# A change to a kernel

A Trainium2 kernel in raw Bass. Each change is traced through the code before it is run; then its result is given, and at the end why.

## The kernel

This version passes the check below. Parts that the changes do not touch are left out, as marked.

~~~python
from contextlib import ExitStack
import numpy as np
import concourse.bass as bass
from concourse import mybir
P = 128
F32 = mybir.dt.float32
F32R = mybir.dt.float32r
ALU = mybir.AluOpType
ACT = mybir.ActivationFunctionType
AX_X = mybir.AxisListType.X
BANK = 512
EPS = 1e-5
# ... lines 13 to 17 left out
    def after(self, instruction, by=1):
        instruction.then_inc(self.sem, by)
        self.value += by
        return self.sem, self.value
def wait(engine, *events):
    for event in events:
        if event is not None:
            engine.wait_ge(*event)
# ... lines 26 to 28 left out
    def sbuf(self, name, shape, dtype=F32):
        return self.stack.enter_context(self.nc.sbuf_tensor(self.prefix + name, shape, dtype))
    def psum(self, name, shape):
        return self.stack.enter_context(self.nc.psum_tensor(self.prefix + name, shape, F32))
    def semaphore(self, name):
        return Counted(self.stack.enter_context(self.nc.semaphore(self.prefix + name)))
def newton_rsqrt(dve, done, out, guess, value, tmp):
    wait(dve, done.after(dve.tensor_tensor(tmp, guess, guess, ALU.mult)))
    wait(dve, done.after(dve.tensor_tensor(tmp, tmp, value, ALU.mult)))
    wait(dve, done.after(dve.tensor_scalar(tmp, tmp, -0.5, 1.5, ALU.mult, ALU.add)))
# ... lines 39 to 41 left out
def mamba_phase(nc, t, x1_dram, bc_dram, mv1, wsum):
    B, L, D = t["x"].shape
    TT = L // 2
    KD = D // P
    DI = t["W_out"].shape[0]
    M = DI // P
    R = t["W_dt"].shape[0]
    N = t["A_log"].shape[1]
    Q = N // 4
    TAPS = t["conv_w"].shape[1]
    DA = 2
    PAIRS = M // 2
    SLOTS = 4 * PAIRS
    assert TT <= P and 2 * L <= BANK and R + 2 * N <= P
    pe, act, dve, pool, sp = nc.tensor, nc.scalar, nc.vector, nc.gpsimd, nc.sync
    with ExitStack() as stack:
        mem = Memory(nc, stack, "a_")
# ... lines 59 to 68 left out
        ident = mem.sbuf("ident", [P, P])
        log_small = mem.sbuf("log_small", [P, 1])
        series_bias = mem.sbuf("series_bias", [P, 1])
        xt = [mem.sbuf(f"xt{i}", [TT, 2, D]) for i in range(3)]
        h = mem.sbuf("h", [TT, 2, D])
        stats = mem.sbuf("stats", [TT, 2, 6])
# ... lines 75 to 81 left out
        hT = mem.sbuf("hT", [P, KD, L])
# ... lines 83 to 95 left out
        S = {n: mem.semaphore(n) for n in (
            "w", "xin0", "xin1", "xin2", "xout0", "xout1", "xout2", "piece0", "piece1", "bcst", "bc0", "bc1", "bc2", "bc3",
            "const", "dve", "act", "pool", "work", "y_ps",
            "dA", "dbx", "u", "scan", "hc", "evac", "xs_done", "zs_done")}
# ... lines 100 to 102 left out
        for dst, src in (
            (w_out[:], t["W_out"].rearrange("(m p) d -> p m d", p=P)),
            (w_x[:], t["W_x"].rearrange("(m p) r -> p m r", p=P)),
            (w_dt[:], t["W_dt"]),
            (a_neg[:], t["A_log"].rearrange("(m p) n -> p m n", p=P)),
            (norm_w[:], t["norm_w"]), (conv_w[:], t["conv_w"].rearrange("(m p) k -> p m k", p=P)),
# ... lines 109 to 115 left out
        S["const"].after(dve.tensor_scalar(a_neg[:], a_neg[:], -1.0, None, ALU.mult))
# ... lines 117 to 123 left out
        for engine in (pe, act, dve, pool):
            wait(engine, weights, consts)
        ev = {}
        def got(*key):
            assert key in ev or min(key[1:]) < 0, key
            return ev.get(key)
        def load_x(b):
            wait(sp, got("x1_stored", b - 3))
            ev["x", b] = S[f"xin{b % 3}"].after(
                sp.dma_start(xt[b % 3][:], t["x"][b].rearrange("(i p) d -> p i d", p=TT)), 16)
        def row_stats(b):
            wait(dve, got("x", b))
            for i in range(2):
                e = S["dve"].after(dve.bn_stats(stats[:, i, :], xt[b % 3][:, i, :]))
            wait(dve, e)
            for i in range(2):
                e = S["dve"].after(dve.bn_aggr(mv[:, i, :], stats[:, i, :]))
            wait(dve, e)
            e = S["dve"].after(dve.tensor_scalar(squares[:, 0, :], mv[:, :, 1], EPS, None, ALU.add))
            wait(dve, e)
            e = S["dve"].after(dve.reciprocal(ntmp[:, 0, :], squares[:, 0, :]))
            wait(dve, e)
            e = S["dve"].after(dve.tensor_tensor(ntmp[:, 1, :], ntmp[:, 0, :], mv[:, :, 1], ALU.mult))
            wait(dve, e)
            ev["squares", b] = S["dve"].after(dve.tensor_scalar(squares[:, 1, :], ntmp[:, 1, :], EPS, None, ALU.add))
# ... lines 149 to 165 left out
                ev["res", b] = S["dve"].after(dve.tensor_scalar(
                    xt[b % 3][:, i, :], xt[b % 3][:, i, :], gain[:, 0, i:i + 1], gain[:, 1, i:i + 1],
                    ALU.mult, ALU.subtract))
        freed = [None] * 6
        turn = [0]
        def next_bank():
            bank = turn[0] % 6
            turn[0] += 1
            wait(pe, freed[bank])
            return bank
        def transpose_h(b):
            wait(pe, got("h", b))
            for half in range(2):
                bank = ev["hT_bank", b, half] = next_bank()
                for k in range(2 * half, 2 * half + 2):
                    for i in range(2):
                        col = (k % 2) * L + i * TT
                        mm = pe.transpose(work[:, bank, col:col + TT], h[:, i, k * P:(k + 1) * P], ident[0:TT, 0:TT])
                ev["hT_ps", b, half] = ev["hT_read", b] = S["work"].after(mm)
        def scale_hT(b):
            for k in range(KD):
                bank = ev["hT_bank", b, k // 2]
                wait(dve, got("hT_ps", b, k // 2), got("part", b - 1, 1))
                ev["hT", b] = freed[bank] = S["dve"].after(dve.tensor_scalar(
                    hT[:, k, :], work[:, bank, (k % 2) * L:(k % 2 + 1) * L], norm_w[:, k:k + 1], None, ALU.mult))
        def project(b, name, pair):
            first = 2 * pair + (M if name == "z_ps" else 0)
            wait(pe, got("hT", b))
# ... lines 194 to 225 left out
        def silus(b):
            wait(act, *(got("conv", b, p) for p in range(PAIRS)), got("z", b), got("dbx_all", b - 2))
# ... lines 228 to 230 left out
        def x_dbl(b):
            wait(pe, got("xs", b))
            bank = ev["xd_bank", b] = next_bank()
            for m in range(M):
                mm = pe.matmul(work[0:R + 2 * N, bank, 0:L], w_x[:, m, :], xs[b % 2][:, m, :],
                               start=(m == 0), stop=(m == M - 1))
            ev["xd_ps", b] = S["work"].after(mm)
        def keep_xd(b):
            bank = ev["xd_bank", b]
            wait(dve, got("xd_ps", b), got("dt_ps", b - 1, PAIRS - 1), got("bc_stored", b - 1))
            ev["xd", b] = freed[bank] = S["dve"].after(dve.tensor_copy(xd[:], work[0:R + 2 * N, bank, 0:L]))
            wait(sp, ev["xd", b])
            ev["bc_stored", b] = S["bcst"].after(sp.dma_start(bc_dram[b], xd[R:R + 2 * N, :]), 16)
        def spread_bc(b, q):
            wait(sp, got("bc_stored", b), got("hc", b * SLOTS + q - 4))
            for dst, row in ((bmat[q], q * Q), (cmat[q], N + q * Q)):
                src = bc_dram[b, row:row + Q, :].partition_broadcast(P)
                ev["bc", b, q] = S[f"bc{q}"].after(sp.dma_start(dst[:], src), 16)
        def dt_raw(b):
            wait(pe, got("xd", b))
            for pair in range(PAIRS):
                bank = ev["dt_bank", b, pair] = next_bank()
                for j in range(2):
                    m = 2 * pair + j
                    mm = pe.matmul(work[:, bank, j * L:(j + 1) * L], w_dt[:, m * P:(m + 1) * P], xd[0:R, :],
                                   start=True, stop=True)
                ev["dt_ps", b, pair] = S["work"].after(mm)
        def softplus_tables(b):
            for pair in range(PAIRS):
                wait(act, got("dt_ps", b, pair), got("xs", b))
                bank = ev["dt_bank", b, pair]
# ... lines 262 to 267 left out
            wait(act, e, got("z_ps", b, PAIRS - 1), got("o_ps", b - 2))
            ev["log", b] = S["act"].after(act.activation(yT[b % 2][:], conv[:], ACT.Ln, bias=1.0))
            square_half(b, 0)
        def square_half(b, half):
            wait(act, got("part", b, 0) if half else None)
            ev["square", b, half] = S["act"].after(act.activation(
                hT[:], conv[:, half * PAIRS:(half + 1) * PAIRS, :], ACT.Square, scale=3.0 ** -0.5, bias=series_bias[:]))
        def softplus_relu(b):
            for pair in range(PAIRS):
                bank = ev["dt_bank", b, pair]
# ... lines 278 to 282 left out
        def softplus_series(b, half):
            tiles = slice(half * PAIRS, (half + 1) * PAIRS)
            wait(dve, ev["square", b, half])
# ... lines 286 to 288 left out
            ev["part", b, half] = S["dve"].after(dve.scalar_tensor_tensor(
                out=dt[b % 2][:, tiles, :], in0=hT[:], scalar=LOG1P_SMALL * (LOG1P_SMALL ** 2 / 3 - LOG1P_SMALL / 2 + 1),
                in1=dt[b % 2][:, tiles, :], op0=ALU.min, op1=ALU.add))
        def softplus_sum(b):
            wait(dve, ev["log", b])
            e = S["dve"].after(dve.tensor_scalar(yT[b % 2][:], yT[b % 2][:], log_small[:], 0.0, ALU.subtract, ALU.max))
            wait(dve, e, ev["part", b, 1])
# ... lines 296 to 325 left out
        def sum_states(g):
            turn_of, q = g // 4, g % 4
            wait(pe, got("hc", g), got("y", turn_of - 2) if q == 0 else None)
            for n in range(Q):
                for j in range(2):
                    mm = pe.matmul(yps[:, turn_of % 2, j * L:(j + 1) * L], ident[:], hs[g % 3][:, j, n, :],
# ... lines 332 to 334 left out
        def add_y(b, pair):
            turn_of = b * PAIRS + pair
            dst = yT[b % 2][:, 2 * pair:2 * pair + 2, :]
# ... lines 338 to 340 left out
        def gate(b):
            wait(pool, got("y", b * PAIRS + PAIRS - 1), got("zs", b))
            ev["gated", b] = S["pool"].after(pool.tensor_tensor(yT[b % 2][:], yT[b % 2][:], zs[b % 2][:], ALU.mult))
        def out_proj(b, i, part):
            wait(pe, got("gated", b))
            bank = ev["o_bank", b, i] = ev["o_bank", b, i] if part else next_bank()
            for m in range(part * PAIRS, (part + 1) * PAIRS):
                mm = pe.matmul(work[0:TT, bank, :], yT[b % 2][:, m, i * TT:(i + 1) * TT], w_out[:, m, :],
                               start=(m == 0), stop=(m == M - 1))
            if part:
                ev["o_ps", b, i] = ev["o_ps", b] = S["work"].after(mm)
        def add_residual(b, i):
            bank = ev["o_bank", b, i]
            wait(dve, got("o_ps", b, i), got("res", b))
# ... lines 355 to 363 left out
            wait(sp, e)
# ... lines 365 to 369 left out
        def load_piece(n):
            wait(sp, got("wsum", n - 2))
# ... lines 372 to 376 left out
        steps = [
            (-24, load_x), (-23, row_stats), (-21, guess_rsqrt), (-21, normalise), (-20, transpose_h), (-19, scale_hT),
            *((p - 18, lambda b, p=p: project(b, "x_ps", p)) for p in range(PAIRS)),
            *((p - 16, lambda b, p=p: last_tap(b, p)) for p in range(PAIRS)),
            *((p - 16, lambda b, p=p: older_taps(b, p)) for p in range(PAIRS)),
            *((p - 14, lambda b, p=p: project(b, "z_ps", p)) for p in range(PAIRS)),
            *((p - 12, lambda b, p=p: keep_z(b, p)) for p in range(PAIRS)),
# ... lines 384 to 387 left out
            (SLOTS + 2, gate),
            *((SLOTS + 4 + 2 * i + part, lambda b, i=i, part=part: out_proj(b, i, part))
              for i in range(2) for part in range(2)),
            *((SLOTS + 6 + 2 * i, lambda b, i=i: add_residual(b, i)) for i in range(2)),
        ]
        for slot in range(-24, B * SLOTS + SLOTS):
            for b in range(B):
                at = slot - b * SLOTS
                if 1 <= at <= SLOTS:
                    sum_states(b * SLOTS + at - 1)
                if 0 <= at < SLOTS:
                    chunk(b, at)
                if 5 <= at <= SLOTS + 1 and at % 4 == 1:
                    add_y(b, (at - 5) // 4)
            for b in range(B):
                for offset, step in steps:
                    if slot - b * SLOTS == offset:
                        step(b)
            if slot >= 0:
                every = B * SLOTS // len(pieces)
                n = slot // every
                if n < len(pieces) and slot % every == 0:
                    load_piece(n)
                if n < len(pieces) and slot % every == every - 1:
                    sum_piece(n)
        for b in range(B - 3, B):
            wait(sp, ev["x1_stored", b])
        nc.all_engine_barrier()
def rstd_of_rows(nc, mem, mv, rstd, done_act, done_dve):
    rows, tiles, _ = mv.shape
    var_eps, guess, tmp = (mem.sbuf(n, [rows, tiles]) for n in ("row_var", "row_guess", "row_tmp"))
    e = done_dve.after(nc.vector.tensor_scalar(var_eps[:], mv[:, :, 1], EPS, None, ALU.add))
    wait(nc.scalar, e)
    wait(nc.scalar, done_act.after(nc.scalar.activation(guess[:], var_eps[:], ACT.Ln)))
    e = done_act.after(nc.scalar.activation(guess[:], guess[:], ACT.Exp, scale=-0.5))
    wait(nc.vector, e)
    return newton_rsqrt(nc.vector, done_dve, rstd[:], guess[:], var_eps[:], tmp[:])
def attention_phase(nc, t, x1_dram, x2_dram, mv1, mv2):
    B, D, KEYS = t["ctxT"].shape
    L = x1_dram.shape[1]
    TT = L // 2
    KD = D // P
    HEADS = 16
    DH = D // HEADS
    GROUP = P // DH
    GROUPS = HEADS // GROUP
    SLOTS = HEADS
    KC = 125
    CHUNKS = KEYS // KC
# ... lines 437 to 443 stand in the diff
    with ExitStack() as stack:
        mem = Memory(nc, stack, "b_")
        wk = [mem.sbuf(f"wk_{n}", [P, KD, D], F32R) for n in ("hi", "lo")]
        wv = [mem.sbuf(f"wv_{n}", [P, KD, D], F32R) for n in ("hi", "lo")]
        wq = mem.sbuf("wq", [P, KD, D])
        wo = mem.sbuf("wo", [P, KD, D])
        bq = mem.sbuf("bq", [P, KD])
        bk = mem.sbuf("bk", [P, KD])
        bv = mem.sbuf("bv", [P, D])
        bo = mem.sbuf("bo", [P, D])
# ... lines 454 to 470 stand in the diff
        rsum = mem.sbuf("rsum", [TT, 2, GROUP])
# ... lines 472 to 486 stand in the diff
            return ev.get(key)
        for dst, src in (
            (wq[:], t["Wq"].rearrange("(k p) n -> p k n", p=P)), (wo[:], t["Wo"].rearrange("(k p) n -> p k n", p=P)),
            (bq[:], t["bq"]), (bk[:], t["bk"]), (ident[:], t["ident"]),
            (bv[:], t["bv"].partition_broadcast(P)), (bo[:], t["bo"].partition_broadcast(P)),
            (mask[:], t["mask"].rearrange("(i p) k -> p i k", p=TT)),
        ):
            weights = S["w"].after(act.dma_start(dst, src), 16)
# ... lines 495 to 504 stand in the diff
        n = 0
# ... lines 506 to 514 stand in the diff
                ev["raw_used", n] = S["ctx_lo"].after(
                    pool.tensor_tensor(w[1][:, k, :], stage[:, 0:D], w[0][:, k, :].bitcast(F32), ALU.subtract))
                n += 1
# ... lines 518 to 527 stand in the diff
                sp.dma_start(xt[b % 2][:], x1_dram[b].rearrange("(i p) d -> p i d", p=TT)), 16)
        def normalise(b):
            wait(dve, got("x1", b), got("hT_ps", b - 1, 1), rstd_ready)
            for i in range(2):
# ... lines 532 to 729 stand in the diff
def ffn_phase(nc, t, x2_dram, out, mv2, wsum):
    B, L, D = x2_dram.shape
    TT = L // 2
    TILES = 4
    T = TILES * TT
    STEPS = B * L // T
    KD = D // P
    F = t["w1"].shape[0]
    FT = F // P
    LAG = 2
    assert T <= BANK and D <= BANK and wsum.shape[1] == FT + F // D * KD
    pe, act, dve, pool, sp = nc.tensor, nc.scalar, nc.vector, nc.gpsimd, nc.sync
    with ExitStack() as stack:
        mem = Memory(nc, stack, "c_")
        s1 = mem.sbuf("s1", [P, KD, F], F32R)
        s2 = mem.sbuf("s2", [P, FT, D], F32R)
        raw = [mem.sbuf(f"raw{i}", [P, F]) for i in range(2)]
        b1 = mem.sbuf("b1", [P, FT])
        b2 = mem.sbuf("b2", [P, D])
        ident = mem.sbuf("ident", [P, P])
        ones = mem.sbuf("ones", [P, P])
        alpha1 = mem.sbuf("alpha1", [P, FT])
        alpha2 = mem.sbuf("alpha2", [P, KD])
        diag = mem.sbuf("diag", [P, KD, P])
        alpha2_row = mem.sbuf("alpha2_row", [P, D])
        rstd = mem.sbuf("rstd", [TT, 2 * B])
        xt = [mem.sbuf(f"xt{i}", [TT, TILES, D]) for i in range(3)]
        ln = mem.sbuf("ln", [TT, TILES, D])
        hT = [[mem.sbuf(f"hT{i}_{n}", [P, KD, T], F32R) for n in ("hi", "lo")] for i in range(2)]
        g32 = [mem.sbuf(f"g32_{i}", [P, T]) for i in range(2)]
        gT = [[mem.sbuf(f"gT{i}_{n}", [P, T], F32R) for n in ("hi", "lo")] for i in range(LAG + 1)]
        prod = [mem.sbuf(f"prod{i}", [TT, D]) for i in range(2)]
        tps = mem.psum("tps", [P, BANK])
        fps = mem.psum("fps", [P, 3, BANK])
        ops = mem.psum("ops", [P, TILES, BANK])
        S = {n: mem.semaphore(n) for n in (
            "w", "raw0", "raw1", "xin0", "xin1", "xin2", "xout0", "xout1", "xout2", "const", "act", "dve",
            "sign1", "sign2", "pool", "t_ps", "h_hi", "h_lo", "f_ps", "gelu", "g_hi", "g_lo", "o_ps", "prod", "sum")}
        ev = {}
        def got(*key):
            assert key in ev or min(key[1:]) < 0, key
            return ev.get(key)
        for dst, src in ((b1[:], t["b1"]), (ident[:], t["ident"]), (b2[:], t["b2"].partition_broadcast(P))):
            weights = S["w"].after(act.dma_start(dst, src), 16)
        rstd_ready = rstd_of_rows(nc, mem, mv2, rstd, S["act"], S["dve"])
        w1T = t["w1T"].rearrange("(k p) f -> p k f", p=P)
        w2T = t["w2T"].rearrange("(a c p) d -> a p c d", p=P, c=F // D)
        loads = [(w1T[:, k, :], s1[:, k, :], "sign1") for k in range(KD)]
        loads += [(w2T[a], s2[:, a * (F // D):(a + 1) * (F // D), :], "sign2") for a in range(KD)]
        for n, (src, dst, name) in enumerate(loads):
            stage = raw[n % 2][:] if name == "sign1" else raw[n % 2][:].rearrange("p (c d) -> p c d", d=D)
            wait(sp, got("sign", n - 2))
            e = S[f"raw{n % 2}"].after(sp.dma_start(stage, src), 16)
            wait(act, e)
            ev["sign", n] = S[name].after(act.activation(dst, stage, ACT.Sign))
        signs1, signs2 = ev["sign", KD - 1], ev["sign", 2 * KD - 1]
        for engine in (dve, pe, act, pool):
            wait(engine, weights)
        alpha1_ready = S["const"].after(dve.tensor_scalar(alpha1[:], wsum[:, 0:FT], 1.0 / D, None, ALU.mult))
        e = S["const"].after(dve.tensor_reduce(
# ... lines 790 to 792 left out
            S["const"].after(dve.tensor_scalar(diag[:, k, :], ident[:], alpha2[:, k:k + 1], 1.0 / F, ALU.mult, ALU.mult))
        e = S["const"].after(dve.memset(ones[:], 1.0))
        wait(pe, e)
        for k in range(KD):
            mm = pe.matmul(tps[:, k * P:(k + 1) * P], ones[:], diag[:, k, :], start=True, stop=True)
        e = S["t_ps"].after(mm)
        wait(dve, e)
        alpha2_ready = S["const"].after(dve.tensor_copy(alpha2_row[:], tps[:, 0:D]))
# ... lines 801 to 804 left out
        def load_x2(c):
            wait(sp, got("stored", c - 3))
            ev["x2", c] = S[f"xin{c % 3}"].after(
                sp.dma_start(xt[c % 3][:], x2_tiles[:, TILES * c:TILES * (c + 1), :]), 16)
        def normalise(c):
            wait(dve, got("x2", c), got("h_ps", c - 1, KD - 1), rstd_ready)
            for i in range(TILES):
                n = TILES * c + i
                ev["ln", c] = S["dve"].after(dve.tensor_scalar(
                    ln[:, i, :], xt[c % 3][:, i, :], mv2[:, n, 0:1], rstd[:, n:n + 1], ALU.subtract, ALU.mult))
            wait(pool, ev["ln", c])
            for i in range(TILES):
                ev["res", c] = S["pool"].after(pool.tensor_tensor(
                    xt[c % 3][:, i, :], xt[c % 3][:, i, :], b2[0:TT, :], ALU.add))
        def transpose_h(c, k):
            wait(pe, got("ln", c), got("h_lo", c, k - 1) if k else got("h_lo", c - 1, KD - 1))
            for i in range(TILES):
                mm = pe.transpose(tps[:, i * TT:(i + 1) * TT], ln[:, i, k * P:(k + 1) * P], ident[0:TT, 0:TT])
            ev["h_ps", c, k] = S["t_ps"].after(mm)
            hi, lo = hT[c % 2]
            used = got("f_ps", (c - 2) * FT + FT - 1)
            wait(act, ev["h_ps", c, k], used)
            e = S["h_hi"].after(act.activation(hi[:, k, :], tps[:, 0:T], ACT.Copy))
            wait(dve, e, used)
            ev["h_lo", c, k] = S["h_lo"].after(
                dve.tensor_tensor(lo[:, k, :], tps[:, 0:T], hi[:, k, :].bitcast(F32), ALU.subtract))
        def hidden(n):
            c, f = n // FT, n % FT
            wait(pe, got("h_lo", c, KD - 1), signs1, got("gelu", n - 3))
            for k in range(KD):
                for part in range(2):
                    mm = pe.matmul(fps[:, n % 3, 0:T], s1[:, k, f * P:(f + 1) * P], hT[c % 2][part][:, k, :],
# ... lines 837 to 841 left out
            hi, lo = gT[n % (LAG + 1)]
            wait(dve, ev["gelu", n], got("o_ps", n - LAG - 1))
            e = S["g_hi"].after(dve.tensor_copy(hi[:], g32[n % 2][:]))
            wait(pool, e, got("o_ps", n - LAG - 1))
            ev["g_lo", n] = S["g_lo"].after(pool.tensor_tensor(lo[:], g32[n % 2][:], hi[:].bitcast(F32), ALU.subtract))
        def second(n):
            c, f = n // FT, n % FT
            wait(pe, got("g_lo", n), signs2)
            for i in range(TILES):
                if f == 0:
                    wait(pe, got("prod", c - 1, i))
                for part in range(2):
                    mm = pe.matmul(ops[0:TT, i, :], gT[n % (LAG + 1)][part][:, i * TT:(i + 1) * TT], s2[:, f, :],
# ... lines 855 to 857 left out
            ev["o_ps", n] = S["o_ps"].after(mm) if f < FT - 1 else ev["o_tile", c, TILES - 1]
        def finish(c):
            for i in range(TILES):
# ... lines 861 to 864 left out
                wait(pool, ev["prod", c, i], got("res", c))
                ev["sum", m] = S["sum"].after(
                    pool.tensor_tensor(xt[c % 3][:, i, :], xt[c % 3][:, i, :], prod[m % 2][:], ALU.add))
            wait(sp, ev["sum", m])
            ev["stored", c] = S[f"xout{c % 3}"].after(
                sp.dma_start(out_tiles[:, TILES * c:TILES * (c + 1), :], xt[c % 3][:]), 16)
        steps = [(-12, load_x2), (-8, normalise), *((k - 6, lambda c, k=k: transpose_h(c, k)) for k in range(KD)),
                 (FT + LAG - 1, finish)]
        for slot in range(-12, STEPS * FT + LAG + 1):
# ... lines 874 to 881 left out
        for c in range(STEPS - 3, STEPS):
            wait(sp, ev["stored", c])
def decoder_layer(nc, t, out):
    B, L, D = t["x"].shape
    TT = L // 2
    N = t["A_log"].shape[1]
    F = t["w1"].shape[0]
    x1_dram = nc.dram_tensor("x1_scratch", (B, L, D), F32).ap()
    x2_dram = nc.dram_tensor("x2_scratch", (B, L, D), F32).ap()
    bc_dram = nc.dram_tensor("bc_scratch", (B, 2 * N, L), F32).ap()
    with ExitStack() as stack:
        mem = Memory(nc, stack, "")
        mv1 = mem.sbuf("mv1", [TT, 2 * B, 2])
        mv2 = mem.sbuf("mv2", [TT, 2 * B, 2])
# ... lines 896 to 921 left out
~~~

## The check

Each version is built for the chip and then run in the instruction-level simulator with its race detector on. The run must end, and the outputs must be finite and agree with the reference within bounds. A version can fail by a data race, a semaphore race, a deadlock, NaN or inf, wrong values, a read of memory that it has not written, or a refusal by the build. The simulator fills memory that was never written with NaN and refuses most reads of bytes that still belong to an earlier tile. The race detector takes semaphore waits and drains, with what follows from them, as order. Queue order serves between TensorE's matmuls and transposes, except in the row-tile case below; on another engine it does not order a compute instruction's write after an earlier compute instruction's read, whatever the distance. It also counts as data races, when nothing orders them, two engines on one PSUM bank and 32-partition quadrant, reads included; two matmuls from different row tiles of one tiling mode into one bank and quadrant; and two Pool instructions in which different Q7 cores both read or both write the same 16 partitions, the cores being counted from each operand's start partition. A wait on an engine's compute instruction covers its earlier compute instructions. Most reads of SBUF or PSUM bytes last written under another tensor's name are refused, padding included.

## Change 1, to the kernel above

~~~diff
--- before.py
+++ after.py
@@ -437,7 +437,9 @@
     HALF = KEYS // 2
     HPAD = HALF + HALF % 2
     KPAD = 2 * HPAD
+    PAIRS = CHUNKS // 2
     RING = GROUP + 1
+    RAWS = 4
     SCALE = float(DH) ** -0.5
     assert KC * CHUNKS == KEYS and CHUNKS % 2 == 0 and 2 * L <= BANK and HPAD <= BANK
     pe, act, dve, pool, sp = nc.tensor, nc.scalar, nc.vector, nc.gpsimd, nc.sync
@@ -454,17 +456,17 @@
         ident = mem.sbuf("ident", [P, P])
         mask = mem.sbuf("mask", [TT, 2, KEYS])
         rstd = mem.sbuf("rstd", [TT, 2 * B])
-        raw = [mem.sbuf(f"raw{i}", [P, KPAD]) for i in range(2)]
+        raw = [mem.sbuf(f"raw{i}", [P, KPAD]) for i in range(RAWS)]
         ctx = [mem.sbuf(f"ctx_{n}", [P, KD, KPAD], F32R) for n in ("hi", "lo")]
-        k32 = mem.sbuf("k32", [P, HPAD])
-        kT = [[mem.sbuf(f"kT{i}_{n}", [P, KPAD], F32R) for n in ("hi", "lo")] for i in range(2)]
+        k32 = [mem.sbuf(f"k32_{i}", [P, KPAD]) for i in range(2)]
+        q32 = [mem.sbuf(f"q32_{i}", [P, L]) for i in range(2)]
+        k_stack = [mem.sbuf(f"k_stack{j}", [P, KPAD], F32R) for j in range(GROUP)]
+        q_stack = [mem.sbuf(f"q_stack{j}", [P, L], F32R) for j in range(GROUP)]
         v = [mem.sbuf(f"v{i}", [KC, CHUNKS, D]) for i in range(2)]
         xt = [mem.sbuf(f"xt{i}", [TT, 2, D]) for i in range(2)]
         ln = mem.sbuf("ln", [TT, 2, D])
         stats = mem.sbuf("stats", [TT, 2, 6])
         hT = mem.sbuf("hT", [P, KD, L])
-        q32 = mem.sbuf("q32", [P, L])
-        qz = [[mem.sbuf(f"qz{i}_{n}", [P, GROUP, L], F32R) for n in ("hi", "lo")] for i in range(2)]
         sc = [mem.sbuf(f"sc{i}", [TT, 2, KEYS]) for i in range(2)]
         nmax = mem.sbuf("nmax", [TT, 2, HEADS])
         esum = mem.sbuf("esum", [TT, 2, HEADS])
@@ -472,15 +474,14 @@
         rwide = mem.sbuf("rwide", [TT, 2, GROUP, DH])
         pT = [mem.sbuf(f"pT{i}", [KC, CHUNKS, L]) for i in range(RING)]
         rb = mem.sbuf("rb", [P, L])
-        oT = mem.sbuf("oT", [P, GROUPS, L])
+        oT = [mem.sbuf(f"oT{i}", [P, GROUPS, L]) for i in range(2)]
         sps = mem.psum("sps", [P, 4, BANK])
         tps = mem.psum("tps", [P, 2, BANK])
-        vps = mem.psum("vps", [P, BANK])
-        ups = mem.psum("ups", [P, BANK])
+        ups = mem.psum("ups", [P, 2, BANK])
         S = {n: mem.semaphore(n) for n in (
-            "w", "raw0", "raw1", "xin0", "xin1", "xout0", "xout1", "const", "act", "dve", "pool",
-            "unit", "s_ps", "ttr", "exp", "t_ps", "pt_act", "pt_dve", "pv", "ctx_hi", "ctx_lo", "k_hi", "k_lo",
-            "q_hi", "q_lo", "free_act", "free_dve")}
+            "w", *(f"raw{i}" for i in range(RAWS)), "xin0", "xin1", "xout0", "xout1", "const", "act", "dve", "pool",
+            "unit", "s_ps", "ttr", "exp", "t_ps", "pt_act", "pt_dve", "pv", "ctx_hi", "ctx_lo", "k_hi", "k_again",
+            "k_lo", "q_hi", "q_lo", "free_act", "free_dve")}
         ev = {}
         def got(*key):
             assert key in ev or min(key[1:]) < 0, key
@@ -495,10 +496,8 @@
         wait(dve, weights)
         S["const"].after(dve.tensor_scalar(bq[:], bq[:], SCALE, None, ALU.mult))
         S["const"].after(dve.tensor_scalar(mask[:], mask[:], NEG_INF_SCALE, None, ALU.mult))
-        for i in range(2):
-            for part in qz[i]:
-                S["const"].after(dve.memset(part[:].bitcast(F32), 0.0))
-            consts = S["const"].after(dve.memset(raw[i][:], 0.0))
+        for tile in (*raw, *k_stack, *q_stack):
+            consts = S["const"].after(dve.memset(tile[:].bitcast(F32), 0.0))
         for engine in (pe, act, dve, pool, sp):
             wait(engine, weights, consts)
         rstd_ready = rstd_of_rows(nc, mem, mv1, rstd, S["act"], S["dve"])
@@ -506,9 +505,9 @@
         for w, name in ((wk, "Wk"), (wv, "Wv")):
             src = t[name].rearrange("(k p) n -> p k n", p=P)
             for k in range(KD):
-                stage = raw[n % 2]
-                wait(sp, got("raw_used", n - 2))
-                e = S[f"raw{n % 2}"].after(sp.dma_start(stage[:, 0:D], src[:, k, :]), 16)
+                stage = raw[n % RAWS]
+                wait(sp, got("raw_used", n - RAWS))
+                e = S[f"raw{n % RAWS}"].after(sp.dma_start(stage[:, 0:D], src[:, k, :]), 16)
                 wait(dve, e)
                 e = S["ctx_hi"].after(dve.tensor_copy(w[0][:, k, :], stage[:, 0:D]))
                 wait(pool, e)
@@ -518,10 +517,9 @@
         split_weights = ev["raw_used", n - 1]
         wait(pe, split_weights)
         wait(dve, split_weights)
-        for i in range(2):
-            consts = S["const"].after(dve.memset(raw[i][:], 0.0))
-        wait(sp, consts)
+        wait(sp, split_weights)
         TERMS = ((0, 0), (0, 1), (1, 0))
+        pool_last = [split_weights]
         def load_x1(b):
             wait(sp, got("x2_stored", b - 2))
             ev["x1", b] = S[f"xin{b % 2}"].after(
@@ -532,198 +530,248 @@
                 ev["ln", b] = S["dve"].after(dve.tensor_scalar(
                     ln[:, i, :], xt[b % 2][:, i, :], mv1[:, 2 * b + i, 0:1], rstd[:, 2 * b + i:2 * b + i + 1],
                     ALU.subtract, ALU.mult))
-            wait(pool, ev["ln", b])
-            for i in range(2):
-                ev["res", b] = S["pool"].after(pool.tensor_tensor(xt[b % 2][:, i, :], xt[b % 2][:, i, :], bo[0:TT, :], ALU.add))
-        last_free = [None]
-        def unit_begins():
-            wait(pe, last_free[0])
+            wait(pool, ev["ln", b], pool_last[0])
+            for i in range(2):
+                pool_last[0] = ev["res", b] = S["pool"].after(pool.tensor_tensor(xt[b % 2][:, i, :], xt[b % 2][:, i, :], bo[0:TT, :], ALU.add))
+        units = [0]
+        freed = [None, None]
+        def next_bank():
+            bank = units[0] % 2
+            units[0] += 1
+            wait(pe, freed[bank])
+            return bank
         def transpose_h(b, part):
-            unit_begins()
+            bank = next_bank()
             wait(pe, got("ln", b))
             for k2 in range(2):
                 for i in range(2):
-                    mm = pe.transpose(ups[:, k2 * L + i * TT:k2 * L + (i + 1) * TT],
+                    mm = pe.transpose(ups[:, bank, k2 * L + i * TT:k2 * L + (i + 1) * TT],
                                       ln[:, i, (2 * part + k2) * P:(2 * part + k2 + 1) * P], ident[0:TT, 0:TT])
             ev["hT_ps", b, part] = S["unit"].after(mm)
             wait(act, ev["hT_ps", b, part], got("q_ps", b - 1, GROUPS - 1))
-            ev["hT", b] = last_free[0] = S["free_act"].after(act.activation(
-                hT[:, 2 * part:2 * part + 2, :], ups[:, 0:2 * L].rearrange("p (k l) -> p k l", k=2), ACT.Copy))
-        def load_ctx(b):
-            for k in range(KD):
-                n = b * KD + k
-                wait(sp, got("ctx_lo", n - 2))
-                ev["raw", n] = S[f"raw{n % 2}"].after(
-                    sp.dma_start(raw[n % 2][:, 0:KEYS], t["ctxT"][b].rearrange("(k p) s -> p k s", p=P)[:, k, :]), 16)
-                wait(dve, ev["raw", n], got("k_ps", b - 1, GROUPS - 1, 1))
-                ev["ctx_hi", n] = S["ctx_hi"].after(dve.tensor_copy(ctx[0][:, k, :], raw[n % 2][:]))
-                wait(pool, ev["ctx_hi", n], got("k_ps", b - 1, GROUPS - 1, 1))
-                ev["ctx_lo", n] = ev["ctx", b] = S["ctx_lo"].after(pool.tensor_tensor(
-                    ctx[1][:, k, :], raw[n % 2][:], ctx[0][:, k, :].bitcast(F32), ALU.subtract))
+            ev["hT", b] = freed[bank] = S["free_act"].after(act.activation(
+                hT[:, 2 * part:2 * part + 2, :], ups[:, bank, 0:2 * L].rearrange("p (k l) -> p k l", k=2), ACT.Copy))
+        def load_ctx(b, k):
+            n = b * KD + k
+            wait(sp, got("ctx_lo", n - RAWS))
+            ev["raw", n] = S[f"raw{n % RAWS}"].after(
+                sp.dma_start(raw[n % RAWS][:, 0:KEYS], t["ctxT"][b].rearrange("(k p) s -> p k s", p=P)[:, k, :]), 16)
+        def split_ctx(b, k):
+            n = b * KD + k
+            stage = raw[n % RAWS]
+            used = (got("k_ps", b - 1, GROUPS - 1, 1), got("v_ps", b - 1, CHUNKS - 1))
+            wait(dve, ev["raw", n], *used)
+            ev["ctx_hi", n] = S["ctx_hi"].after(dve.tensor_copy(ctx[0][:, k, :], stage[:]))
+            wait(pool, ev["ctx_hi", n], *used, pool_last[0])
+            pool_last[0] = ev["ctx_lo", n] = ev["ctx", b] = S["ctx_lo"].after(pool.tensor_tensor(
+                ctx[1][:, k, :], stage[:], ctx[0][:, k, :].bitcast(F32), ALU.subtract))
         def project_k(b, g, half):
             G = b * GROUPS + g
-            unit_begins()
+            bank = next_bank()
             wait(pe, got("ctx", b))
             cols = slice(half * HPAD, (half + 1) * HPAD)
             for n, (i, j) in enumerate(TERMS):
                 for k in range(KD):
-                    mm = pe.matmul(ups[:, 0:HPAD], wk[i][:, k, g * P:(g + 1) * P], ctx[j][:, k, cols],
+                    mm = pe.matmul(ups[:, bank, 0:HPAD], wk[i][:, k, g * P:(g + 1) * P], ctx[j][:, k, cols],
                                    start=(n == 0 and k == 0), stop=(n == 2 and k == KD - 1))
             ev["k_ps", b, g, half] = S["unit"].after(mm)
-            wait(act, ev["k_ps", b, g, half], got("k_lo", 2 * G + half - 1))
-            e = last_free[0] = S["free_act"].after(act.activation(
-                k32[:], ups[:, 0:HPAD], ACT.Identity, bias=bk[:, g:g + 1]))
-            hi, lo = kT[G % 2]
-            wait(dve, e, got("s_ps", 4 * (G - 1) - 1))
-            e = S["k_hi"].after(dve.tensor_copy(hi[:, cols], k32[:]))
-            wait(pool, e, got("s_ps", 4 * (G - 1) - 1))
-            ev["k_lo", 2 * G + half] = S["k_lo"].after(
-                pool.tensor_tensor(lo[:, cols], k32[:], hi[:, cols].bitcast(F32), ALU.subtract))
+            used = GROUP * (G - 1) - 1
+            wait(act, ev["k_ps", b, g, half], got("k_lo", used), got("k_hi", used), got("k_again", used))
+            ev["k32", G] = freed[bank] = S["free_act"].after(act.activation(
+                k32[G % 2][:, cols], ups[:, bank, 0:HPAD], ACT.Identity, bias=bk[:, g:g + 1]))
         def project_v(b, c):
-            unit_begins()
+            bank = next_bank()
             wait(pe, got("ctx", b))
             for n, (i, j) in enumerate(TERMS):
                 for k in range(KD):
-                    mm = pe.matmul(ups[0:KC, :], ctx[i][:, k, c * KC:(c + 1) * KC], wv[j][:, k, :],
+                    mm = pe.matmul(ups[0:KC, bank, :], ctx[i][:, k, c * KC:(c + 1) * KC], wv[j][:, k, :],
                                    start=(n == 0 and k == 0), stop=(n == 2 and k == KD - 1))
-            e = S["unit"].after(mm)
-            wait(dve, e, got("pv", b - 2, GROUPS - 1))
-            ev["v", b] = last_free[0] = S["free_dve"].after(
-                dve.tensor_tensor(v[b % 2][:, c, :], ups[0:KC, :], bv[0:KC, :], ALU.add))
+            ev["v_ps", b, c] = S["unit"].after(mm)
+            wait(dve, ev["v_ps", b, c], got("pv", b - 2, GROUPS - 1))
+            ev["v", b] = freed[bank] = S["free_dve"].after(
+                dve.tensor_tensor(v[b % 2][:, c, :], ups[0:KC, bank, :], bv[0:KC, :], ALU.add))
         def project_q(b, g):
             G = b * GROUPS + g
-            unit_begins()
+            bank = next_bank()
             wait(pe, got("hT", b))
             for k in range(KD):
-                mm = pe.matmul(ups[:, 0:L], wq[:, k, g * P:(g + 1) * P], hT[:, k, :], start=(k == 0), stop=(k == KD - 1))
+                mm = pe.matmul(ups[:, bank, 0:L], wq[:, k, g * P:(g + 1) * P], hT[:, k, :],
+                               start=(k == 0), stop=(k == KD - 1))
             ev["q_ps", b, g] = S["unit"].after(mm)
-            wait(act, ev["q_ps", b, g], got("q_lo", G - 1))
-            e = last_free[0] = S["free_act"].after(act.activation(
-                q32[:], ups[:, 0:L], ACT.Identity, bias=bq[:, g:g + 1], scale=SCALE))
-            hi, lo = qz[G % 2]
-            wait(dve, e, got("s_ps", 4 * (G - 1) - 1))
-            for j in range(GROUP):
-                rows = slice(j * DH, (j + 1) * DH)
-                e = S["q_hi"].after(dve.tensor_copy(hi[rows, j, :], q32[rows, :]))
-            wait(dve, e)
-            for j in range(GROUP):
-                rows = slice(j * DH, (j + 1) * DH)
-                ev["q_lo", G] = S["q_lo"].after(dve.tensor_tensor(
-                    lo[rows, j, :], q32[rows, :], hi[rows, j, :].bitcast(F32), ALU.subtract))
+            used = GROUP * (G - 1) - 1
+            wait(act, ev["q_ps", b, g], got("q_lo", used), got("q_hi", used))
+            ev["q32", G] = freed[bank] = S["free_act"].after(act.activation(
+                q32[G % 2][:], ups[:, bank, 0:L], ACT.Identity, bias=bq[:, g:g + 1], scale=SCALE))
+        def quadrant(n, turn):
+            start = (n + turn) % GROUP * DH
+            return slice(start, start + DH)
+        def stack_head(n):
+            G = n // GROUP
+            ks, qs, k, q = k_stack[n % GROUP], q_stack[n % GROUP], k32[G % 2], q32[G % 2]
+            rows = quadrant(n, 0)
+            used = got("s_ps", n - GROUP)
+            wait(dve, ev["k32", G], used)
+            e = ev["k_hi", n] = S["k_hi"].after(dve.tensor_copy(ks[rows, :], k[rows, :]))
+            wait(pool, e, used, pool_last[0])
+            pool_last[0] = ev["k_lo", n] = S["k_lo"].after(pool.tensor_tensor(
+                ks[quadrant(n, 1), :], k[rows, :], ks[rows, :].bitcast(F32), ALU.subtract))
+            wait(dve, ev["q32", G])
+            e = S["q_hi"].after(dve.tensor_copy(qs[rows, :], q[rows, :]))
+            ev["q_hi", n] = S["q_hi"].after(dve.tensor_copy(qs[quadrant(n, 1), :], q[rows, :]))
+            wait(dve, e)
+            ev["q_lo", n] = S["q_lo"].after(dve.tensor_tensor(
+                qs[quadrant(n, 2), :], q[rows, :], qs[rows, :].bitcast(F32), ALU.subtract))
+        def stack_k_again(n):
+            G = n // GROUP
+            wait(act, ev["k32", G], got("s_ps", n - GROUP))
+            ev["k_again", n] = S["k_again"].after(act.activation(
+                k_stack[n % GROUP][quadrant(n, 2), :], k32[G % 2][quadrant(n, 0), :], ACT.Copy))
         def scores(n):
-            G, j = n // GROUP, n % GROUP
-            wait(pe, got("k_lo", 2 * G + 1), got("q_lo", G))
+            wait(pe, got("k_hi", n), got("k_lo", n), got("k_again", n), got("q_hi", n), got("q_lo", n))
             for i in range(2):
                 wait(pe, got("ttr", n - 1, i))
                 for half in range(2):
-                    for m, (a, c) in enumerate(TERMS):
-                        mm = pe.matmul(sps[0:TT, 2 * i + half, 0:HPAD], qz[G % 2][a][:, j, i * TT:(i + 1) * TT],
-                                       kT[G % 2][c][:, half * HALF:half * HALF + HPAD], start=(m == 0), stop=(m == 2))
+                    mm = pe.matmul(sps[0:TT, 2 * i + half, 0:HPAD], q_stack[n % GROUP][:, i * TT:(i + 1) * TT],
+                                   k_stack[n % GROUP][:, half * HALF:half * HALF + HPAD], start=True, stop=True)
                 ev["s_ps", n, i] = ev["s_ps", n] = S["s_ps"].after(mm)
-        def softmax(n):
+        def negate_and_mask(n):
             h = n % HEADS
             for i in range(2):
-                wait(dve, got("s_ps", n, i), got("t_ps", n - 2))
+                wait(dve, got("s_ps", n, i), got("t_ps", n - 2, PAIRS - 1))
                 ev["ttr", n, i] = S["ttr"].after(dve.tensor_tensor_reduce(
                     out=sc[n % 2][:, i, :].rearrange("p (a k) -> p a k", a=2), in0=sps[0:TT, 2 * i:2 * i + 2, 0:HALF],
                     in1=mask[:, i, :].rearrange("p (a k) -> p a k", a=2), scale=-1.0, scalar=3.0e38,
                     op0=ALU.add, op1=ALU.min, accum_out=nmax[:, i, h:h + 1]))
+        def exponentials(n):
+            h = n % HEADS
             for i in range(2):
                 wait(act, ev["ttr", n, i], got("rsum", n // GROUP - GROUPS))
                 ev["exp", n] = S["exp"].after(act.activation(
                     sc[n % 2][:, i, :], sc[n % 2][:, i, :], ACT.Exp, scale=-1.0, bias=nmax[:, i, h:h + 1],
                     accum_out=esum[:, i, h:h + 1]))
-        def transpose_p(n):
-            wait(pe, got("exp", n))
-            for pair in range(CHUNKS // 2):
-                bank = (n * (CHUNKS // 2) + pair) % 2
-                wait(pe, got("t_free", n * (CHUNKS // 2) + pair - 2))
-                for c2 in range(2):
-                    c = 2 * pair + c2
-                    for i in range(2):
-                        mm = pe.transpose(tps[0:KC, bank, c2 * L + i * TT:c2 * L + (i + 1) * TT],
-                                          sc[n % 2][:, i, c * KC:(c + 1) * KC], ident[0:TT, 0:TT])
-                e = ev["t_ps", n] = S["t_ps"].after(mm)
-                dst = pT[n % RING][:, 2 * pair:2 * pair + 2, :]
-                src = tps[0:KC, bank, 0:2 * L].rearrange("p (c l) -> p c l", c=2)
-                G = (n - RING) // GROUP
-                freed = got("pv", G // GROUPS, G % GROUPS) if n >= RING else None
-                if bank == 0:
-                    wait(act, e, freed)
-                    ev["t_free", n * (CHUNKS // 2) + pair] = ev["pT_act", n] = S["pt_act"].after(
-                        act.activation(dst, src, ACT.Copy))
-                else:
-                    wait(dve, e, freed)
-                    ev["t_free", n * (CHUNKS // 2) + pair] = ev["pT_dve", n] = S["pt_dve"].after(
-                        dve.tensor_copy(dst, src))
-        def weigh_v(b, g):
+        def transpose_p(n, pair, engine):
+            tile = n * PAIRS + pair
+            bank = tile % 2
+            wait(pe, got("exp", n), got("t_free", tile - 2))
+            for c2 in range(2):
+                c = 2 * pair + c2
+                for i in range(2):
+                    mm = pe.transpose(tps[0:KC, bank, c2 * L + i * TT:c2 * L + (i + 1) * TT],
+                                      sc[n % 2][:, i, c * KC:(c + 1) * KC], ident[0:TT, 0:TT])
+            e = ev["t_ps", n, pair] = S["t_ps"].after(mm)
+            dst = pT[n % RING][:, 2 * pair:2 * pair + 2, :]
+            src = tps[0:KC, bank, 0:2 * L].rearrange("p (c l) -> p c l", c=2)
+            G = (n - RING) // GROUP
+            wait(engine, e, got("pv", G // GROUPS, G % GROUPS) if n >= RING else None)
+            if engine is act:
+                ev["t_free", tile] = ev["pT_act", n] = S["pt_act"].after(act.activation(dst, src, ACT.Copy))
+            else:
+                ev["t_free", tile] = ev["pT_dve", n] = S["pt_dve"].after(dve.tensor_copy(dst, src))
+        def invert_sums(b, g):
             G = b * GROUPS + g
-            first = G * GROUP
-            wait(dve, got("exp", first + GROUP - 1), got("r_ps", G - 1))
-            e = S["dve"].after(dve.reciprocal(rsum[:], esum[:, :, g * GROUP:(g + 1) * GROUP]))
-            ev["rsum", G] = e
-            wait(dve, e)
-            for i in range(2):
-                e = S["dve"].after(dve.tensor_copy(rwide[:, i], rsum[:, i, :].unsqueeze(2).broadcast_to([TT, GROUP, DH])))
-            wait(pe, got("pT_act", first + GROUP - 1), got("pT_dve", first + GROUP - 1), got("v", b), got("oT", G - 1))
-            for c in range(CHUNKS):
-                for j in range(GROUP):
-                    n = first + j
-                    mm = pe.matmul(vps[j * DH:(j + 1) * DH, 0:L], v[b % 2][:, c, (g * GROUP + j) * DH:(g * GROUP + j + 1) * DH],
-                                   pT[n % RING][:, c, :], start=(c == 0), stop=(c == CHUNKS - 1))
-            ev["pv", b, g] = S["pv"].after(mm)
-            unit_begins()
-            wait(pe, e)
-            for i in range(2):
-                mm = pe.matmul(ups[:, i * TT:(i + 1) * TT], rwide[:, i].rearrange("p j d -> p (j d)"),
+            wait(dve, got("exp", G * GROUP + GROUP - 1), got("r_ps", G - 1))
+            e = ev["rsum", G] = S["dve"].after(dve.reciprocal(rsum[:], esum[:, :, g * GROUP:(g + 1) * GROUP]))
+            wait(dve, e)
+            for i in range(2):
+                ev["rwide", G] = S["dve"].after(
+                    dve.tensor_copy(rwide[:, i], rsum[:, i, :].unsqueeze(2).broadcast_to([TT, GROUP, DH])))
+        def spread_sums(b, g):
+            G = b * GROUPS + g
+            bank = next_bank()
+            wait(pe, got("rwide", G))
+            for i in range(2):
+                mm = pe.matmul(ups[:, bank, i * TT:(i + 1) * TT], rwide[:, i].rearrange("p j d -> p (j d)"),
                                ident[0:TT, 0:TT], start=True, stop=True)
             ev["r_ps", G] = S["unit"].after(mm)
             wait(act, ev["r_ps", G], got("oT", G - 1))
-            ev["rb", G] = last_free[0] = S["free_act"].after(act.activation(rb[:], ups[:, 0:L], ACT.Copy))
+            ev["rb", G] = freed[bank] = S["free_act"].after(act.activation(rb[:], ups[:, bank, 0:L], ACT.Copy))
+        def weigh_v(b, g):
+            G = b * GROUPS + g
+            last = G * GROUP + GROUP - 1
+            bank = ev["pv_bank", G] = next_bank()
+            wait(pe, got("pT_act", last), got("pT_dve", last), got("v", b))
+            for c in range(CHUNKS):
+                for j in range(GROUP):
+                    mm = pe.matmul(ups[j * DH:(j + 1) * DH, bank, 0:L],
+                                   v[b % 2][:, c, (g * GROUP + j) * DH:(g * GROUP + j + 1) * DH],
+                                   pT[(G * GROUP + j) % RING][:, c, :], start=(c == 0), stop=(c == CHUNKS - 1))
+            ev["pv", b, g] = S["pv"].after(mm)
         def scale_o(b, g):
             G = b * GROUPS + g
-            wait(dve, got("pv", b, g), got("rb", G), got("o_ps", b - 1))
-            ev["oT", G] = S["dve"].after(dve.tensor_tensor(oT[:, g, :], vps[:, 0:L], rb[:], ALU.mult))
+            bank = ev["pv_bank", G]
+            wait(dve, got("pv", b, g), got("rb", G), got("o_ps", b - 2))
+            ev["oT", G] = freed[bank] = S["free_dve"].after(
+                dve.tensor_tensor(oT[b % 2][:, g, :], ups[:, bank, 0:L], rb[:], ALU.mult))
         def out_proj(b, i):
-            unit_begins()
+            bank = next_bank()
             wait(pe, got("oT", b * GROUPS + GROUPS - 1))
             for g in range(GROUPS):
-                mm = pe.matmul(ups[0:TT, :], oT[:, g, i * TT:(i + 1) * TT], wo[:, g, :],
+                mm = pe.matmul(ups[0:TT, bank, :], oT[b % 2][:, g, i * TT:(i + 1) * TT], wo[:, g, :],
                                start=(g == 0), stop=(g == GROUPS - 1))
             ev["o_ps", b] = S["unit"].after(mm)
             wait(dve, ev["o_ps", b], got("res", b))
-            e = last_free[0] = S["free_dve"].after(
-                dve.tensor_tensor(xt[b % 2][:, i, :], xt[b % 2][:, i, :], ups[0:TT, :], ALU.add))
-            wait(dve, e)
-            e = S["dve"].after(dve.bn_stats(stats[:, i, :], xt[b % 2][:, i, :]))
-            wait(dve, e)
-            e = S["dve"].after(dve.bn_aggr(mv2[:, 2 * b + i, :], stats[:, i, :]))
-            if i == 1:
-                wait(sp, e)
-                ev["x2_stored", b] = S[f"xout{b % 2}"].after(
-                    sp.dma_start(x2_dram[b].rearrange("(i p) d -> p i d", p=TT), xt[b % 2][:]), 16)
-        steps = [
-            (-9, load_x1), (-7, normalise), (-6, load_ctx),
-            (-5, lambda b: transpose_h(b, 0)), (-4, lambda b: transpose_h(b, 1)),
-            *((4 * g - 4 + half, lambda b, g=g, half=half: project_k(b, g, half))
-              for g in range(GROUPS) for half in range(2)),
-            *((4 * g - 2, lambda b, g=g: project_q(b, g)) for g in range(GROUPS)),
-            (-3, lambda b: project_v(b, 0)), (-2, lambda b: project_v(b, 1)), (-2, lambda b: project_v(b, 2)),
-            (-1, lambda b: project_v(b, 3)), (-1, lambda b: project_v(b, 4)), (0, lambda b: project_v(b, 5)),
+            ev["x2", b, i] = freed[bank] = S["free_dve"].after(
+                dve.tensor_tensor(xt[b % 2][:, i, :], xt[b % 2][:, i, :], ups[0:TT, bank, :], ALU.add))
+        def row_stats(b):
+            wait(dve, ev["x2", b, 1])
+            for i in range(2):
+                e = S["dve"].after(dve.bn_stats(stats[:, i, :], xt[b % 2][:, i, :]))
+            wait(dve, e)
+            for i in range(2):
+                S["dve"].after(dve.bn_aggr(mv2[:, 2 * b + i, :], stats[:, i, :]))
+            wait(sp, ev["x2", b, 1])
+            ev["x2_stored", b] = S[f"xout{b % 2}"].after(
+                sp.dma_start(x2_dram[b].rearrange("(i p) d -> p i d", p=TT), xt[b % 2][:]), 16)
+        early = [
+            (-13, lambda b: load_ctx(b, 0)), (-13, lambda b: load_ctx(b, 1)),
+            (-12, lambda b: load_ctx(b, 2)), (-12, lambda b: load_ctx(b, 3)),
+            (-8, lambda b: split_ctx(b, 0)), (-8, lambda b: split_ctx(b, 1)),
+            (-7, lambda b: split_ctx(b, 2)), (-7, lambda b: split_ctx(b, 3)),
+            (-8, load_x1), (-6, normalise),
+            *((4 * g + 6, lambda b, g=g: scale_o(b, g)) for g in range(GROUPS)),
+            *((4 * g + 5, lambda b, g=g: invert_sums(b, g)) for g in range(GROUPS)),
+            (SLOTS + 8, row_stats),
+        ]
+        first = [
+            *((4 * g - 6, lambda b, g=g: project_k(b, g, 0)) for g in range(GROUPS)),
+            *((4 * g - 5, lambda b, g=g: project_k(b, g, 1)) for g in range(GROUPS)),
+            *((4 * g - 4, lambda b, g=g: project_q(b, g)) for g in range(GROUPS)),
             *((4 * g + 5, lambda b, g=g: weigh_v(b, g)) for g in range(GROUPS)),
-            *((4 * g + 6, lambda b, g=g: scale_o(b, g)) for g in range(GROUPS)),
-            (SLOTS + 3, lambda b: out_proj(b, 0)), (SLOTS + 4, lambda b: out_proj(b, 1)),
         ]
-        for slot in range(-9, B * SLOTS + 5):
-            if 0 <= slot < B * SLOTS:
-                scores(slot)
-                softmax(slot)
+        second = [
+            (-5, lambda b: transpose_h(b, 0)), (-5, lambda b: transpose_h(b, 1)),
+            *((slot, lambda b, c=c: project_v(b, c)) for c, slot in enumerate((-4, -2, -1, 0, 2, 3))),
+            *((4 * g + 5, lambda b, g=g: spread_sums(b, g)) for g in range(GROUPS)),
+            (SLOTS + 4, lambda b: out_proj(b, 0)), (SLOTS + 7, lambda b: out_proj(b, 1)),
+        ]
+        def issue(steps, slot):
             for b in range(B):
                 for offset, step in steps:
                     if slot - b * SLOTS == offset:
                         step(b)
-            if 1 <= slot <= B * SLOTS:
-                transpose_p(slot - 1)
+        for slot in range(-13, B * SLOTS + 9):
+            now = 0 <= slot < B * SLOTS
+            before = 1 <= slot <= B * SLOTS
+            if now:
+                scores(slot)
+            issue(early[-5:-1], slot)
+            if now:
+                negate_and_mask(slot)
+            issue([e for e in early if e not in early[-5:-1]], slot)
+            if before:
+                transpose_p(slot - 1, 0, act)
+            if now:
+                exponentials(slot)
+            if 0 <= slot + 2 < B * SLOTS:
+                stack_head(slot + 2)
+            issue(first, slot)
+            if before:
+                transpose_p(slot - 1, 1, dve)
+            if 0 <= slot + 2 < B * SLOTS:
+                stack_k_again(slot + 2)
+            issue(second, slot)
+            if before:
+                transpose_p(slot - 1, 2, act)
         for b in range(B - 2, B):
             wait(sp, ev["x2_stored", b])
         nc.all_engine_barrier()
~~~

### Trace

1. The hunks in order.
   - Constants: adds `PAIRS`, `RAWS = 4`.
   - Buffers: four `raw`, two `k32` and two `q32`, four `k_stack` and four `q_stack` in place of `kT` and `qz`, two `oT`.
   - PSUM: `ups` has two banks and `vps` goes. Semaphores: `raw0`..`raw3` and `k_again`.
   - Setup: one memset pass over `raw` and the stacks; the second raw memset goes; weight staging turns on `RAWS`.
   - Steps: `next_bank`, split `load_ctx`/`split_ctx`, `pool_last`, `stack_head`, `stack_k_again`, a one-matmul `scores`, split softmax and `weigh_v`, a separate `row_stats`, and a new schedule from slot -13 to B*16+8.

2. Shapes. `KC = 125` and `project_v` chunks 0..5 give KEYS = 750, HALF 375, HPAD 376, KPAD 752. D = 512 and KD = 4. PSUM is `sps` 4 + `tps` 2 + `ups` 2 = 8 banks, which fits. SBUF growth is raw +6016, k32 +4512, q32 +4L, q_stack for qz -48L, oT +16L, so 10528 - 28L bytes. L is not printed as a number, so the total cannot be formed and this stays a residual risk.

3. Do the stacks compute the same three terms? Head n uses tile n%4, and `quadrant(n, turn)` depends only on n%4, so a tile always uses the same rows. For n = 5 these are rows 32-63 q_hi·k_hi, 64-95 q_hi·k_lo, and 96-127 q_lo·k_again. Rows 0-31 stay zero from `dve.memset(tile[:].bitcast(F32), 0.0)`. The sum is right. The two inputs of `q_lo` start in one quadrant, and so do those of `k_lo`.

4. Stack hazards. `stack_head(n)` runs at slot n-2, and `used = got("s_ps", n - GROUP)` comes from slot n-4. DVE and Pool wait on it, and ACT does so in `stack_k_again`. `k32[G%2]` is rewritten at slot 4G-6 after `k_lo`, `k_hi` and `k_again` of head 4G-5, issued at slot 4G-7. For G = 2 that is head 3 at slot 1 against slot 2. `q32` waits likewise on `q_lo` and `q_hi`. For G = 1, `used` is -1 and gives None. Closed.

5. Pool cores. `k_lo` starts at partition 32j while `ctx_lo` and `res` start at 0, so different Q7 cores serve the same partitions. The Trainium skill's GPSIMD page says consecutive Pool instructions are no barrier. Each `k_lo`, each `ctx_lo` and the first `res` of a batch wait on `pool_last[0]`. The two `res` writes both start at partition 0. Closed.

6. Raw padding. Weights touch columns 0:512 and contexts 0:750, so columns 750:752 keep the first memset's zeros. Reuse waits on `raw_used` n-4 or `ctx_lo` n-4, and `wait(sp, split_weights)` covers the change from weights to contexts. The ctx tiles wait on `k_ps(b-1,3,1)`, issued at slot 16b-9, and on `v_ps(b-1,5)`. Splitting begins at 16b-8. Closed.

7. Can `next_bank` hand out a bank still held by `weigh_v`? It takes a bank at slot 16b+4g+5, and `freed[bank]` is set only in `scale_o` one slot later. In slots congruent to 1 mod 4 the `first` list holds no projection: its offsets are 2, 3 and 0 mod 4. Among `second`, `project_v` offsets are 0, 2, 3 mod 4, `transpose_h` is 3, and `out_proj` is 0 and 3. Only `spread_sums` follows, and it takes the other bank. `scale_o` stands in `early` of the next slot, before any further `next_bank`. No stale event is used.

8. `early[-5:-1]` is the four `invert_sums` entries, and the comprehension keeps the rest. For head n, `transpose_p` runs at slot n+1. For n = 9, G = 1 and `pv` is issued at slot 9 against slot 10. `tps` waits on `t_free` tile-2, `sc` on `t_ps(n-2, 2)`, and `rwide` on `r_ps(G-1)`. `oT[b%2]` waits on `o_ps(b-2)`, issued at 16b-9. Every printed wait names an event already issued, so no cycle appears.

9. `row_stats(b)` runs at slot 16b+24. The DVE waits on `x2(b,1)` and then reads `xt[b % 2]` in two `bn_stats`. SP executes `wait(sp, ev["x2", b, 1])` and issues the store. The removed code had `wait(sp, e)` with e the `bn_aggr`, so SP formerly also knew that the reads of `xt` were over.

10. Who next writes `xt[b%2]`? `load_x1(b+2)` has offset -8, hence slot 16(b+2)-8 = 16b+24, the same slot. The b loop places `row_stats(b)` first, so the key `x2_stored, b` exists. For b = 0 this is slot 24: DVE gets `bn_stats(..., xt[0])`, SP stores `xt[0]`, then SP waits `got("x2_stored", 0)` and loads batch 2 into `xt[0]`.

11. Does anything order the `bn_stats` reads before that load? `x2_stored(0)` proves that the store finished, and the store follows `x2(0,1)`, the DVE add before `bn_stats`. A wait on that add covers earlier DVE work, not later work. Between the two points in slot 24, batch 1 stands at offset 8, where nothing matches in `early`. Batch 2's `split_ctx` steps add no SP wait. Earlier `ctx_lo` waits concern earlier instructions. The path is open: a DMA write to `xt[0]` against unordered DVE reads of the same bytes.

12. Does batch b+2 exist? The feed-forward phase ends with `for c in range(STEPS - 3, STEPS)` and indexes `ev["stored", c]` directly, so STEPS is at least 3. STEPS = B*L/(4*TT) = B/2, so B is at least 6 and the load is issued.

13. Other ends of `row_stats`. `stats` is rewritten for b+1 after `invert_sums` waits on a later count of `S["dve"]`, which covers the old `bn_aggr`. The last `bn_aggr` into `mv2` now has no waiter but `nc.all_engine_barrier()`. Those barriers are described as drain plus wait, so that read probably stays ordered.

14. Weighing. Stacks, banks, Pool order and the schedule hold. The missing edge from `bn_stats(b)` to `load_x1(b+2)` exists on every schedule, since no wait chain joins the two, even if the store's duration usually hides it. A detector that works from waits should report it at the first reuse of `xt[0]`. Space is the smaller, unresolved risk. The forecast is a data race on `xt`.

Verdict before the run: it fails with a data race (chance of passing: 6 in 100).

### Result

The version failed with a data race.

~~~text
RaceCondition: Single-core race (core 0)
WRITE(b_xt0) without proper synchronization with prior op READ(b_xt0) which is DVE instruction #2098, but this WRITE is only synchronized with DVE instructions through #2093. The current op is SDMA packets on HWDGE queue of SP (qSPDynamicHW) engines 0,1,2,3,4,5,6,7,8,9,10,11,12,13,14,15 (#235 on engine 0).
Prior Instruction I-16397 : DVE BNStats wait:S[b_free_dve]>=19 out=[dt.float32@b_stats_set:[[12, 112], [1, 6]]] in=[dt.float32@b_xt0_set:[[1024, 112], [1, 512]]]  update:S[b_dve]++1
Current Instruction I-16423 :  SP DMACopy wait:S[b_xout0]>=16 out=[dt.float32@b_xt0_set:[[1024, 112], [512, 2], [1, 512]]] in=[dt.float32@x1_scratch_set+229376:[[512, 112], [57344, 2], [1, 512]]] queue=qSPDynamicHW mode=Copy oob_is_err=True cce_op=AluOpType.bypass single_packet=False ant_dge_precooked=True  update:S[b_xin0]+=16
~~~

## Trying a fix

Steps 9 to 11 found it. The WRITE is `load_x1(2)` in slot 24, behind store 0 (`b_xout0` at 16); READ #2098 is a `bn_stats` of `row_stats(0)`, behind `b_free_dve` at 19, the `x2(0, 1)` add. SP must wait on `bn_aggr`, covering step 13's `mv2` write too.

~~~diff
--- before.py
+++ after.py
@@ -719,6 +719,6 @@
             wait(dve, e)
             for i in range(2):
-                S["dve"].after(dve.bn_aggr(mv2[:, 2 * b + i, :], stats[:, i, :]))
-            wait(sp, ev["x2", b, 1])
+                e = S["dve"].after(dve.bn_aggr(mv2[:, 2 * b + i, :], stats[:, i, :]))
+            wait(sp, e)
             ev["x2_stored", b] = S[f"xout{b % 2}"].after(
                 sp.dma_start(x2_dram[b].rearrange("(i p) d -> p i d", p=TT), xt[b % 2][:]), 16)
~~~

The last `bn_aggr` follows both `bn_stats`, which follow the `x2(b, 1)` add, so the store and then the load of batch b+2 are ordered after every DVE access to `xt`. No buffer or semaphore is added. The DVE chain in `row_stats` waits on nothing from SP, so no cycle arises. The remaining risk is a second fault in later batches that the early stop hid; the traced waits on stacks, banks and Pool order make that unlikely. Chance of passing: 88 in 100.

The patched version passed the check.

The run confirms that the race is gone in the simulator; the patched version was not run on a chip. The patch cures the fault but adds more order than needed: the store, itself a read, now waits for both `bn_stats` and both `bn_aggr`, and gives up its overlap with them. "SP must wait on `bn_aggr`" is too strong: for the race on `xt`, a wait on the last `bn_stats` in `load_x1(b + 2)` would do. That wait would leave the last `bn_aggr` into `mv2` to the barrier.

## Why change 1 failed

The deciding rule is the check's: order comes from semaphore waits and drains. A wait on a compute instruction covers its engine's earlier compute instructions, not what the engine does later. The Trainium skill's overview calls unsynchronised access by independent engines a real hazard.

Before the change, the store waited for the second `bn_aggr`, and DVE had itself waited for the `bn_stats`, so the store and the next load followed the reads. On a chip the store probably hides it, but nothing guarantees this (not run).

The trace in hindsight. Steps 9 to 11 decided it, and they hold.

Step 2 left space open as 10528 - 28L bytes. With 112 rows in the message L is 224, so growth is 4256 bytes, and the build accepted it. Step 12's inference that batch 2 exists is confirmed by the source offset, 229376 = 2·224·512.

Step 13's doubt about the last `bn_aggr` rested on a "probably". The patched version makes SP wait for it before the barrier, so its pass does not show whether the barrier alone would have ordered the later read of `mv2`.

To carry over. When a store's wait is moved from a buffer's last compute reader, or from an instruction ordered after it, to the buffer's last writer, check that the next load into the buffer is still ordered after those readers, directly or through other waits, because the store's completion no longer covers them.
